# A change to a kernel

A Trainium2 kernel in Tile for eight cores. Each change is traced through the code before it is run; then its result is given, and at the end why.

## The inputs

From the reference program:

~~~python
kernel_name = 'mk_seq_preln_d1_jaxref_r8_ea5418'
~~~

The reference program's inputs, by name, type and shape, before any split over the cores:

~~~text
L0_attn_x: bfloat16 [2, 1024, 256]
L0_attn_W_K: bfloat16 [16, 128, 256]
L0_attn_W_Q: bfloat16 [16, 128, 256]
L0_attn_W_V: bfloat16 [16, 128, 256]
L0_attn_W_O: bfloat16 [256, 2048]
L0_ffn_router_weight: bfloat16 [32, 256]
L0_ffn_e_score_correction_bias: bfloat16 [32]
L0_ffn_gate_proj: bfloat16 [32, 128, 256]
L0_ffn_up_proj: bfloat16 [32, 128, 256]
L0_ffn_down_proj: bfloat16 [32, 256, 128]
L0_ffn_shared_gate: bfloat16 [256, 256]
L0_ffn_shared_up: bfloat16 [256, 256]
L0_ffn_shared_down: bfloat16 [256, 256]
~~~

## The kernel

This version passes the check below.

~~~python
import concourse.bass as bass
from concourse import mybir
from concourse.masks import make_identity
from contextlib import ExitStack
BF = mybir.dt.bfloat16
F32 = mybir.dt.float32
FH = mybir.dt.float16
ALU = mybir.AluOpType
ACTF = mybir.ActivationFunctionType
AX = mybir.AxisListType
ENG = mybir.EngineType
RG = [list(range(8))]
SCALE = 128 ** -0.5
SHIFT = -3.0
R_MIN, R_MAX = 1.7e-5, 4096.0
LAT = 0.2
class Plan:
    def __init__(self, pools, caps):
        self.ops, self.pools, self.caps = [], pools, caps
        self.writers, self.readers = {}, {}
        self.bank = {}
        self.order_dep = {}
    def op(self, eng, dur, fn, r=(), w=(), a=(), f=(), x=0.0, chain=None, bias=0.0):
        engs = eng if isinstance(eng, tuple) else (eng,)
        durs = dur if isinstance(dur, tuple) else (dur,) * len(engs)
        i = len(self.ops)
        deps = set()
        r, w = list(r), list(w)
        for t in r:
            deps |= set(self.writers.get(t, []))
        for t in w:
            deps |= set(self.readers.get(t, []))
            deps |= set(self.writers.get(t, []))
        if chain is not None:
            if chain in self.order_dep:
                deps.add(self.order_dep[chain])
            self.order_dep[chain] = i
        for t in r:
            self.readers.setdefault(t, []).append(i)
        for t in w:
            self.writers[t] = [i]
            self.readers[t] = []
        self.ops.append(dict(engs=engs, durs=durs, fn=fn, deps=deps, a=tuple(a), f=tuple(f), x=x, bias=bias, w=w))
        return i
    def run(self):
        ops = self.ops
        n = len(ops)
        succ = [[] for _ in range(n)]
        for i, o in enumerate(ops):
            for d in o["deps"]:
                succ[d].append(i)
        rank = [0.0] * n
        for i in reversed(range(n)):
            o = ops[i]
            rank[i] = min(o["durs"]) + o["x"] + max([rank[j] + (LAT if ops[j]["engs"] != o["engs"] else 0.03) for j in succ[i]], default=0.0)
        prio = [rank[i] + ops[i]["bias"] for i in range(n)]
        free = {}
        npred = [len(o["deps"]) for o in ops]
        ready = {i for i in range(n) if npred[i] == 0}
        done, start, where = {}, {}, {}
        banks = {p: {b: 0.0 for b in range(k)} for p, k in self.pools.items()}
        used = {}
        caprel = {}
        seq = []
        def est(i, e):
            o = ops[i]
            t = free.get(e, 0.0)
            for d in o["deps"]:
                same = where[d] == e
                t = max(t, done[d] + (0.0 if same and e == "P" else 0.05 if same and not ops[d]["x"] else LAT))
            for cls, _ in o["a"]:
                pool, cap = self.caps[cls]
                if not banks[pool] or used.get(cls, 0) >= cap:
                    return None
                t = max(t, min(banks[pool].values()))
            return t
        while ready:
            best = None
            cand = []
            for i in ready:
                for e, du in zip(ops[i]["engs"], ops[i]["durs"]):
                    t = est(i, e)
                    if t is not None:
                        cand.append((t, i, e, du))
            assert cand, [ops[i]["a"] for i in ready]
            pick = {}
            for t, i, e, du in cand:
                if i not in pick or t + du < pick[i][0] + pick[i][3]:
                    pick[i] = (t, i, e, du)
            cand = list(pick.values())
            t0 = min(c[0] for c in cand)
            e0 = min(cand, key=lambda c: c[0])[2]
            near = [c for c in cand if c[2] == e0 and c[0] <= t0 + 0.04]
            t, i, e, du = max(near, key=lambda c: prio[c[1]])
            o = ops[i]
            for cls, tok in o["a"]:
                free_ = banks[self.caps[cls][0]]
                b = min(free_, key=lambda k: free_[k])
                free_.pop(b)
                self.bank[tok] = b
                used[cls] = used.get(cls, 0) + 1
                caprel[tok] = cls
            start[i], done[i], where[i] = t, t + du + o["x"], e
            free[e] = t + du
            for tok in o["f"]:
                banks[self.caps[caprel[tok]][0]][self.bank[tok]] = t + du + LAT
                used[caprel[tok]] -= 1
            ready.discard(i)
            seq.append(i)
            for j in succ[i]:
                npred[j] -= 1
                if npred[j] == 0:
                    ready.add(j)
        assert len(seq) == n
        pos = {i: k for k, i in enumerate(seq)}
        for i in sorted(seq, key=lambda i: (start[i], pos[i])):
            assert all(start[d] <= start[i] for d in ops[i]["deps"])
            ops[i]["fn"](where[i]) if len(ops[i]["engs"]) > 1 else ops[i]["fn"]()
        self.start, self.done = start, done
        return max(done.values())
class Direct:
    def __init__(self, pools, caps):
        self.caps = caps
        self.free = {p: list(range(k)) for p, k in pools.items()}
        self.bank, self.cls = {}, {}
    def take(self, cls, tok):
        self.bank[tok] = self.free[self.caps[cls][0]].pop(0)
        self.cls[tok] = cls
    def give(self, tok):
        self.free[self.caps[self.cls[tok]][0]].append(self.bank[tok])
    def op(self, eng, dur, fn, r=(), w=(), a=(), f=(), x=0.0, chain=None, bias=0.0):
        for cls, tok in a:
            self.take(cls, tok)
        fn(eng[0]) if isinstance(eng, tuple) else fn()
        for tok in f:
            self.give(tok)
def input_shard_spec():
    return {}
def kernel(tc, ins, outs):
    nc = tc.nc
    x = ins["L0_attn_x"].rearrange("b t d -> (b t) d")
    out = outs[0].rearrange("b t d -> (b t) d")
    wq = ins["L0_attn_W_Q"].rearrange("h i d -> (h i) d")
    wk = ins["L0_attn_W_K"].rearrange("h i d -> (h i) d")
    wv = ins["L0_attn_W_V"].rearrange("h i d -> (h i) d")
    wo = ins["L0_attn_W_O"]
    rw = ins["L0_ffn_router_weight"]
    rb = ins["L0_ffn_e_score_correction_bias"]
    wg = ins["L0_ffn_gate_proj"].rearrange("e i d -> (e i) d")
    wu = ins["L0_ffn_up_proj"].rearrange("e i d -> (e i) d")
    wd = ins["L0_ffn_down_proj"].rearrange("e h i -> (e h) i")
    sg, su, sd = ins["L0_ffn_shared_gate"], ins["L0_ffn_shared_up"], ins["L0_ffn_shared_down"]
    V, A, G, PE = nc.vector, nc.scalar, nc.gpsimd, nc.tensor
    pid = nc.sync.partition_id()
    with ExitStack() as ctx:
        cp = ctx.enter_context(tc.sbuf_pool(name="cp", bufs=1))
        w2 = ctx.enter_context(tc.sbuf_pool(name="w2", bufs=2))
        dr = ctx.enter_context(tc.tile_pool(name="dr", bufs=1, space=bass.MemoryType.DRAM))
        pp = ctx.enter_context(tc.psum_pool(name="pp", bufs=1))
        order = ctx.enter_context(ExitStack())
        order.enter_context(tc.manual_schedule(engines={ENG.PE, ENG.Activation, ENG.DVE, ENG.Pool, ENG.SP}))
        xs = [cp.tile([128, 4, 256], BF, name=f"x{c}") for c in range(4)]
        def load_x(eng, c):
            eng.dma_start(out=xs[c][:], in_=x[c * 512:(c + 1) * 512, :].rearrange("(j p) d -> p j d", p=128))
        def loadT(name, src, rows, cols):
            t = cp.tile([128, cols // 128, rows], BF, name=name)
            nc.sync.dma_start_transpose(out=t[:], in_=src)
            return t
        load_x(A, 0)
        load_x(A, 1)
        wqT = loadT("wqT", wq[bass.ds(pid * 256, 256), :], 256, 256)
        wkT = loadT("wkT", wk[bass.ds(pid * 256, 256), :], 256, 256)
        wvT = loadT("wvT", wv[bass.ds(pid * 256, 256), :], 256, 256)
        load_x(nc.sync, 2)
        woT = loadT("woT", wo[:, bass.ds(pid * 256, 256)], 256, 256)
        load_x(nc.sync, 3)
        mine = cp.tile([128, 3072], BF, name="mine")
        nc.sync.dma_start_transpose(out=mine[:, 0:1024].rearrange("p (a r) -> p a r", a=2), in_=wg[bass.ds(pid * 512, 512), :])
        nc.sync.dma_start_transpose(out=mine[:, 1024:2048].rearrange("p (a r) -> p a r", a=2), in_=wu[bass.ds(pid * 512, 512), :])
        nc.sync.dma_start_transpose(out=mine[:, 2048:3072].rearrange("p (a r) -> p a r", a=1), in_=wd[bass.ds(pid * 1024, 1024), :])
        xo = cp.tile([128, 2, 256], BF, name="xo")
        xv = x.rearrange("(T cc rp) d -> cc rp T d", T=2, cc=2)
        for cc in range(2):
            nc.sync.dma_start(out=xo[cc * 64:(cc + 1) * 64, :, :], in_=xv[cc][bass.ds(pid * 64, 64), :, :])
        bias = cp.tile([128, 32], BF, name="bias")
        nc.sync.dma_start(out=bias[:], in_=rb.rearrange("(o e) -> o e", o=1).broadcast_to([128, 32]))
        shn = []
        for nm, src in (("sgn", sg), ("sun", su), ("sdn", sd)):
            t = cp.tile([128, 2, 256], BF, name=nm)
            A.dma_start(out=t[:], in_=src.rearrange("(a p) d -> p a d", p=128))
            shn.append(t)
        rwn = cp.tile([32, 256], BF, name="rwn")
        A.dma_start(out=rwn[:], in_=rw[:, :])
        identh = cp.tile([128, 128], FH, name="identh")
        make_identity(nc, identh[:])
        mhalf = cp.tile([128, 4], F32, name="mhalf")
        G.memset(mhalf[:], -0.5)
        shift = cp.tile([128, 1], F32, name="shift")
        G.memset(shift[:], SHIFT)
        ident = cp.tile([128, 128], BF, name="ident")
        make_identity(nc, ident[:])
        vx = []
        for c in range(4):
            t = cp.tile([128, 4, 2, 129], FH, name=f"vx{c}")
            G.memset(t[:, :, :, 128:129], 1.0)
            vx.append(t)
        identf = cp.tile([128, 128], F32, name="identf")
        tri = cp.tile([128, 8, 8], F32, name="tri")
        rwf = cp.tile([128, 2, 32], F32, name="rwf")
        biasf = cp.tile([128, 32], F32, name="biasf")
        rall = cp.tile([128, 32], F32, name="rall")
        banks = [pp.tile([128, 512], F32, name=f"bank{i}") for i in range(8)]
        NP, NS, NH, NC = 14, 3, 8, 4
        Pt = [cp.tile([128, 512], FH, name=f"P{i}") for i in range(NP)]
        sl = [cp.tile([128, 512], BF, name=f"sl{i}") for i in range(NS)]
        hht = [cp.tile([128, 512], BF, name=f"hh{i}") for i in range(NH)]
        hct = [cp.tile([128, 512], BF, name=f"hc{i}") for i in range(NC)]
        pools = {"psum": 8, "P": NP, "s": NS, "hh": NH, "hc": NC}
        caps = {"S": ("psum", 4), "z": ("psum", 3), "m": ("psum", 2), "y": ("psum", 2), "P": ("P", NP), "s": ("s", NS),
                "hh": ("hh", NH), "hc": ("hc", NC)}
        pl = Plan(pools, caps)
        def bk(tok, dt=F32):
            t = banks[pl.bank[tok]][:]
            return t if dt == F32 else t.bitcast(dt)
        def copy(e, out, in_):
            (A.copy if e == "A" else V.tensor_copy)(out, in_)
        AV = ("A", "V")
        xT = [cp.tile([128, 2, 512], FH, name=f"xT{c}") for c in range(4)]
        qT = [cp.tile([128, 2, 512], FH, name=f"qT{c}") for c in range(4)]
        kT = [cp.tile([128, 2, 512], FH, name=f"kT{c}") for c in range(4)]
        X_ARR = (2.7, 3.4, 7.0, 9.0)
        def load_op(tok, t):
            pl.op("dma", 0.0, lambda: None, w=[tok], x=t)
        for c in range(4):
            load_op(("x", c), X_ARR[c])
        for nm, t in (("wq", 6.5), ("wk", 7.5), ("wv", 8.5), ("wo", 10.0), ("mine", 15.0), ("xo", 17.0), ("sh", 9.0), ("bias", 17.0)):
            load_op(nm, t)
        def ln(c):
            st = cp.tile([128, 4, 6], F32, name=f"st{c}")
            mv = cp.tile([128, 4, 2], F32, name=f"mv{c}")
            ve = cp.tile([128, 4], F32, name=f"ve{c}")
            rs = cp.tile([128, 4], F32, name=f"rs{c}")
            xl = {}
            def app(j):
                if not xl:
                    xl["xn"] = w2.tile([128, 4, 256], FH, name="xn")
                V.tensor_scalar(out=xl["xn"][:, j, :], in0=xs[c][:, j, :], scalar1=mv[:, j, 0:1], scalar2=rs[:, j:j + 1],
                                op0=ALU.subtract, op1=ALU.mult)
            step = 1 if c == 0 else 4
            for j in range(4):
                pl.op("V", 0.335, lambda j=j: V.bn_stats(out=st[:, j, :], in_=xs[c][:, j, :]), r=[("x", c)], w=[("st", c, j)])
            for j0 in range(0, 4, step):
                js = range(j0, j0 + step)
                def agg(js=js, j0=j0):
                    for j in js:
                        V.bn_aggr(out=mv[:, j, :], in_=st[:, j, :])
                    V.tensor_scalar_add(ve[:, j0:j0 + step], mv[:, j0:j0 + step, 1], 1e-5)
                pl.op("V", 0.08 * step + 0.2, agg, r=[("st", c, j) for j in js], w=[("mv", c, j) for j in js])
                pl.op("G", 0.35 + 0.16 * step, lambda j0=j0: G.tensor_tensor(
                    out=rs[:, j0:j0 + step], in0=ve[:, j0:j0 + step], in1=mhalf[:, j0:j0 + step], op=ALU.pow),
                    r=[("mv", c, j) for j in js], w=[("rs", c, j) for j in js])
            for j in range(4):
                pl.op("V", 0.256, lambda j=j: app(j), r=[("rs", c, j), ("mv", c, j)], w=[("xn", c, j)])
            for h in range(2):
                tok = ("xTp", c, h)
                def tr(h=h, tok=tok):
                    p = bk(tok, FH)
                    for j in (2 * h, 2 * h + 1):
                        for kb in range(2):
                            PE.transpose(p[:, kb * 256 + (j % 2) * 128:kb * 256 + (j % 2 + 1) * 128], xl["xn"][:, j, kb * 128:(kb + 1) * 128], identh[:])
                pl.op("P", 0.28, tr, r=[("xn", c, 2 * h), ("xn", c, 2 * h + 1)], w=[tok], a=[("m", tok)])
                pl.op(AV, (0.5, 0.331), lambda e, h=h, tok=tok: copy(e, xT[c][:, :, h * 256:(h + 1) * 256], bk(tok, FH)[:, 0:512].rearrange("p (k t) -> p k t", k=2)),
                      r=[tok], w=[("xT", c, h)], f=[tok])
        def qkv(c, u):
            tok = ("qkv", c, u)
            xr = [("xT", c, 0), ("xT", c, 1)]
            if u < 4:
                w, dst = ((wqT, qT), (wkT, kT))[u // 2]
                h = u % 2
                def mm():
                    p = bk(tok)
                    for kb in range(2):
                        PE.matmul(p, lhsT=w[:, kb, h * 128:(h + 1) * 128], rhs=xT[c][:, kb, :], start=kb == 0, stop=kb == 1)
                pl.op("P", 0.58, mm, r=xr + [("wq", "wk")[u // 2]], w=[tok], a=[("S", tok)])
                pl.op(AV, (0.478, 0.598), lambda e: copy(e, dst[c][:, h, :], bk(tok)), r=[tok], w=[("qk"[u // 2], c, h)], f=[tok])
            else:
                def mm():
                    p = bk(tok)
                    for jj in range(2):
                        j = (u - 4) * 2 + jj
                        for kb in range(2):
                            PE.matmul(p[:, jj * 256:(jj + 1) * 256], lhsT=xT[c][:, kb, j * 128:(j + 1) * 128], rhs=wvT[:, kb, :],
                                      start=kb == 0, stop=kb == 1)
                pl.op("P", 0.6, mm, r=[xr[u - 4], "wv"], w=[tok], a=[("S", tok)])
                pl.op(AV, (0.478, 0.598), lambda e: copy(e, vx[c][:, (u - 4) * 2:(u - 3) * 2, :, 0:128],
                      bk(tok).rearrange("p (j h e) -> p j h e", j=2, h=2)), r=[tok], w=[("v", c, u - 4)], f=[tok])
        shT = [cp.tile([128, 2, 256], BF, name=f"shT{i}") for i in range(3)]
        def shared_T(i):
            tok = ("shp", i)
            def tr():
                p = bk(tok, BF)
                for a in range(2):
                    for kb in range(2):
                        PE.transpose(p[:, kb * 256 + a * 128:kb * 256 + (a + 1) * 128], shn[i][:, a, kb * 128:(kb + 1) * 128], ident[:])
            pl.op("P", 0.28, tr, r=["sh"], w=[tok], a=[("m", tok)])
            pl.op(AV, (0.478, 0.331), lambda e: copy(e, shT[i][:].rearrange("p a b -> p (a b)"), bk(tok, BF)[:, 0:512]), r=[tok], w=[("shT", i)], f=[tok])
        def router_T():
            tok = "rwp"
            def tr():
                p = bk(tok, BF)
                for kb in range(2):
                    PE.transpose(p[:, kb * 32:(kb + 1) * 32], rwn[:, kb * 128:(kb + 1) * 128], ident[0:32, 0:32])
            pl.op("P", 0.14, tr, r=["sh"], w=[tok], a=[("m", tok)])
            pl.op(AV, (0.2, 0.13), lambda e: copy(e, rwf[:].rearrange("p a b -> p (a b)"), bk(tok, BF)[:, 0:64]), r=[tok], w=["rwf"], f=[tok])
        def z_alloc(c, h, b):
            return ("z", c, h, b)
        def attn(c, h):
            bias = (12 if c % 2 == 0 else 0) + (3 if h == 0 else 0)
            units = [(c - 1, [k]) for k in range(4)] if c % 2 else []
            units += [(c, [0]), (c, [1]), (c, [2, 3])]
            started = set()
            for ui, (kc, kbs) in enumerate(units):
                tok = ("s", c, h, ui)
                q0s = [kb if kc == c else 0 for kb in kbs]
                ns = [512 - q * 128 for q in q0s]
                offs = [0] + ns[:-1]
                tot = sum(ns)
                pt = ("P", c, h, ui)
                def mm(tok=tok, kc=kc, kbs=kbs, q0s=q0s, ns=ns, offs=offs):
                    p = bk(tok)
                    for kb, q0, nn, off in zip(kbs, q0s, ns, offs):
                        PE.matmul(p[:, off:off + nn], lhsT=kT[kc][:, h, kb * 128:(kb + 1) * 128], rhs=qT[c][:, h, q0 * 128:], start=True, stop=True)
                pl.op("P", 0.00057 * tot, mm, r=[("q", c, h), ("k", kc, h)], w=[tok], a=[("S", tok)], bias=bias)
                etok = ("e", c, h, ui)
                def ex(tok=tok, pt=pt, tot=tot):
                    e = Pt[pl.bank[pt]]
                    A.activation(out=e[:, 0:tot], in_=bk(tok)[:, 0:tot], func=ACTF.Exp, scale=SCALE, bias=shift[:])
                pl.op("A", 0.04 + 0.00104 * tot, ex, r=[tok], w=[etok], a=[("P", pt)], f=[tok], chain="exp", bias=bias)
                if kc == c:
                    if len(kbs) == 2:
                        def msk(pt=pt):
                            e = Pt[pl.bank[pt]]
                            dv = e[:, 0:512].rearrange("p (a b) -> p a b", a=2)[:, :, 0:128]
                            G.affine_select(out=dv, in_=dv, compare_op=ALU.is_ge, fill=0.0, base=0, pattern=[[0, 2], [1, 128]], channel_multiplier=-1)
                        du = 0.36
                    else:
                        def msk(pt=pt):
                            e = Pt[pl.bank[pt]]
                            dv = e[:, 0:128]
                            G.affine_select(out=dv, in_=dv, compare_op=ALU.is_ge, fill=0.0, base=0, pattern=[[1, 128]], channel_multiplier=-1)
                        du = 0.24
                    pl.op("G", du, msk, r=[etok], w=[etok + ("m",)], bias=bias)
                    etok = etok + ("m",)
                for b in range(2):
                    lst = []
                    for kb, q0, off in zip(kbs, q0s, offs):
                        for qt in range(max(q0, 2 * b), 2 * b + 2):
                            lst.append((kb, qt, off + (qt - q0) * 128))
                    if not lst:
                        continue
                    zt = ("z", c, h, b)
                    first = zt not in started
                    started.add(zt)
                    def av(pt=pt, lst=lst, zt=zt, first=first, kc=kc, b=b):
                        z, e = bk(zt), Pt[pl.bank[pt]]
                        for k, (kb, qt, off) in enumerate(lst):
                            PE.matmul(z[:, (qt % 2) * 129:(qt % 2 + 1) * 129], lhsT=e[:, off:off + 128], rhs=vx[kc][:, kb, h, :],
                                      start=first and k == 0, stop=(kc == c and kb == qt), skip_group_check=True)
                    pl.op("P", 0.075 * len(lst), av, w=[zt, pt + ("use",)], r=[etok, ("v", kc, 0), ("v", kc, 1)], a=[("z", zt)] if first else [], f=[pt] if b == 1 else [],
                          chain="zalloc" if first else None, bias=bias)
            for b in range(2):
                z_evac(c, h, b)
            z_tr(c, h)
        def z_evac(c, h, b):
            zt = ("z", c, h, b)
            i = (c * 2 + h) * 4 + b * 2
            r = rall[:, i:i + 2].unsqueeze(2)
            zs = cp.tile([128, 2, 128], FH, name=f"zs{c}{h}{b}")
            zsb[(c, h, b)] = zs
            def ev():
                z = bk(zt)[:, 0:258].rearrange("p (a e) -> p a e", a=2)
                V.reciprocal(r, z[:, :, 128:129])
                V.tensor_tensor(out=zs[:], in0=z[:, :, 0:128], in1=r.to_broadcast([128, 2, 128]), op=ALU.mult)
            pl.op("V", 0.54, ev, r=[zt], w=[("zs", c, h, b)], f=[zt], bias=30)
        zsb, zTs = {}, {}
        def z_tr(c, h):
            tok = ("zp", c, h)
            zT = cp.tile([128, 512], FH, name=f"zT{c}{h}")
            zTs[(c, h)] = zT
            def tr():
                p = bk(tok, FH)
                for qt in range(4):
                    PE.transpose(p[:, qt * 128:(qt + 1) * 128], zsb[(c, h, qt // 2)][:, qt % 2, :], identh[:])
            pl.op("P", 0.28, tr, r=[("zs", c, h, 0), ("zs", c, h, 1)], w=[tok], a=[("m", tok)], bias=30)
            pl.op(AV, (0.5, 0.331), lambda e: copy(e, zT[:], bk(tok, FH)[:, 0:512]), r=[tok], w=[("zT", c, h)], f=[tok], bias=30)
        parts = [cp.tile([128, 4, 256], FH, name=f"part{c}") for c in range(4)]
        def oproj(c, hf):
            tok = ("op", c, hf)
            def mm():
                p = bk(tok)
                for q in range(2):
                    qt = hf * 2 + q
                    for h in range(2):
                        PE.matmul(p[:, q * 256:(q + 1) * 256], lhsT=zTs[(c, h)][:].rearrange("p (a f) -> p f a", f=4)[:, qt, :],
                                  rhs=woT[:, h, :], start=h == 0, stop=h == 1)
            pl.op("P", 0.62, mm, r=[("zT", c, 0), ("zT", c, 1), "wo"], w=[tok], a=[("S", tok)], bias=30)
            pl.op(AV, (0.478, 0.598), lambda e: copy(e, parts[c][:, hf * 2:hf * 2 + 2, :].rearrange("p a b -> p (a b)"), bk(tok)),
                  r=[tok], w=[("part", c, hf)], f=[tok], bias=30)
        res = [cp.tile([128, 256], FH, name=f"res{T}") for T in range(2)]
        def reduce_chunk(c):
            part = parts[c]
            dst = res[c // 2][(c % 2) * 64:(c % 2) * 64 + 64, :]
            def go():
                with tc.collective(replica_groups=RG, shared_outs=[dst], shared_ins=[part[:]], sems=1, stream=f"r{c}") as cc_:
                    (recv,) = cc_.sems
                    inc = cc_.remote_dma_broadcast_einops(dst, part[:], remote_sem=recv, reduce="R (S t) j d -> S (t j) d",
                                                          op=ALU.add)
                    cc_.wait_inc(recv, inc, acquire=[dst], acquire_for_writing=[part[:]])
            pl.op("G", 1.4, go, r=[("part", c, 0), ("part", c, 1)], w=[("res", c)], x=2.3, bias=30)
        info = [{}, {}]
        def rop(*a, **k):
            return pl.op(*a, bias=30, **k)
        def route_tiles(T):
            return dict(
                x1=cp.tile([128, 256], F32, name=f"x1_{T}"), st=cp.tile([128, 6], F32, name=f"st2{T}"),
                mv=cp.tile([128, 2], F32, name=f"mv2{T}"), ve=cp.tile([128, 1], F32, name=f"ve2{T}"),
                rs=cp.tile([128, 1], F32, name=f"rs2{T}"), xn=cp.tile([128, 256], F32, name=f"xn2{T}"),
                xnf=cp.tile([128, 2, 128], F32, name=f"xnf{T}"), xnb=cp.tile([128, 2, 128], BF, name=f"xnb{T}"),
                en=cp.tile([128, 32], F32, name=f"en{T}"), ct=cp.tile([32, 128], BF, name=f"ct{T}"),
                cB=cp.tile([128, 32, 128], BF, name=f"cB{T}"), o=cp.tile([128, 258], BF, name=f"o{T}"))
        def route(T, loaded=False):
            if not info[T]:
                info[T].update(route_tiles(T))
            x1, st, mv, ve, rs, xn, xnf, xnb, en = (info[T][k] for k in ("x1", "st", "mv", "ve", "rs", "xn", "xnf", "xnb", "en"))
            def tk(n):
                return (n, T)
            def a1():
                V.tensor_tensor(out=x1[:], in0=res[T][:], in1=xo[:, T, :], op=ALU.add)
            if not loaded:
                rop("V", 0.335, a1, r=[("res", 2 * T), ("res", 2 * T + 1), "xo"], w=[tk("x1")])
            rop("V", 0.335, lambda: V.bn_stats(out=st[:], in_=x1[:]), r=[tk("x1")], w=[tk("st2")])
            def a2():
                V.bn_aggr(out=mv[:], in_=st[:])
                V.tensor_scalar_add(ve[:], mv[:, 1:2], 1e-5)
            rop("V", 0.28, a2, r=[tk("st2")], w=[tk("mv2")])
            rop("G", 0.5, lambda: G.tensor_tensor(out=rs[:], in0=ve[:], in1=mhalf[:, 0:1], op=ALU.pow), r=[tk("mv2")], w=[tk("rs2")])
            rop("V", 0.325, lambda: V.tensor_scalar(out=xn[:], in0=x1[:], scalar1=mv[:, 0:1], scalar2=rs[:], op0=ALU.subtract, op1=ALU.mult),
                  r=[tk("rs2"), tk("mv2"), tk("x1")], w=[tk("xn2")])
            def tr():
                p = bk(tk("xn2p"))
                for kb in range(2):
                    PE.transpose(p[:, kb * 128:(kb + 1) * 128], xn[:, kb * 128:(kb + 1) * 128], identf[:])
            rop("P", 0.5, tr, r=[tk("xn2"), "identf"], w=[tk("xn2p")], a=[("m", tk("xn2p"))])
            rop("V", 0.331, lambda: V.tensor_copy(xnf[:].rearrange("p a b -> p (a b)"), bk(tk("xn2p"))[:, 0:256]), r=[tk("xn2p")], w=[tk("xnf")])
            rop(AV, (0.264, 0.331), lambda e: copy(e, xnb[:].rearrange("p a b -> p (a b)"), bk(tk("xn2p"))[:, 0:256]), r=[tk("xn2p"), tk("xnf")],
                  w=[tk("xnb")], f=[tk("xn2p")])
            def lg_():
                lg = bk(tk("lg"))[:, 0:32]
                for kb in range(2):
                    PE.matmul(lg, lhsT=xnf[:, kb, :], rhs=rwf[:, kb, :], start=kb == 0, stop=kb == 1)
            rop("P", 0.3, lg_, r=[tk("xnf"), "rwf"], w=[tk("lg")], a=[("m", tk("lg"))])
            rop("A", 0.1 if T == 0 else 2.7, lambda: A.activation(out=en[:], in_=bk(tk("lg"))[:, 0:32], func=ACTF.Exp, scale=-1.0), r=[tk("lg")], w=[tk("en")],
                  f=[tk("lg")], chain="exp" if T == 0 else None)
            gen = route_parts(T)
            for k, du in enumerate((0.95, 0.6, 0.75, 0.85, 0.85, 0.8)):
                rop("V", du, lambda: next(gen, None), r=[tk("en"), "late"], w=[tk("rp")])
            route_e(T)
        def route_parts(T):
            en = info[T]["en"]
            den = w2.tile([128, 32], F32, name="den")
            V.tensor_scalar_add(den[:], en[:], 1.0)
            sc = w2.tile([128, 32], F32, name="sc")
            V.reciprocal(sc[:], den[:])
            sb = w2.tile([128, 32], F32, name="sb")
            V.tensor_tensor(out=sb[:], in0=sc[:], in1=biasf[:], op=ALU.add)
            s4 = sb[:].rearrange("p (g a b) -> p g a b", g=8, a=2)
            mx = w2.tile([128, 8, 2], F32, name="mx")
            sm = w2.tile([128, 8, 2], F32, name="sm")
            V.tensor_tensor(out=mx[:], in0=s4[:, :, :, 0], in1=s4[:, :, :, 1], op=ALU.max)
            V.tensor_tensor(out=sm[:], in0=s4[:, :, :, 0], in1=s4[:, :, :, 1], op=ALU.add)
            yield
            g1 = w2.tile([128, 8], F32, name="g1")
            g2 = w2.tile([128, 8], F32, name="g2")
            gs = w2.tile([128, 8], F32, name="gs")
            V.tensor_tensor(out=g1[:], in0=mx[:, :, 0], in1=mx[:, :, 1], op=ALU.add)
            V.tensor_tensor(out=g2[:], in0=sm[:, :, 0], in1=sm[:, :, 1], op=ALU.max)
            V.tensor_tensor(out=gs[:], in0=g1[:], in1=g2[:], op=ALU.max)
            yield
            ga = w2.tile([128, 8, 8], F32, name="ga")
            gb = w2.tile([128, 8, 8], F32, name="gb")
            gi = gs[:].unsqueeze(2).to_broadcast([128, 8, 8])
            gj = gs[:].unsqueeze(1).to_broadcast([128, 8, 8])
            V.tensor_tensor(out=ga[:], in0=gj, in1=gi, op=ALU.is_gt)
            V.tensor_tensor(out=gb[:], in0=gj, in1=gi, op=ALU.is_equal)
            V.tensor_tensor(out=gb[:], in0=gb[:], in1=tri[:], op=ALU.mult)
            V.tensor_tensor(out=ga[:], in0=ga[:], in1=gb[:], op=ALU.add)
            yield
            rk = w2.tile([128, 8], F32, name="rk")
            V.tensor_reduce(out=rk[:], in_=ga[:], axis=AX.X, op=ALU.add)
            gm = w2.tile([128, 8], F32, name="gm")
            V.tensor_scalar(out=gm[:], in0=rk[:], scalar1=3.5, scalar2=None, op0=ALU.is_lt)
            ms = w2.tile([128, 8, 4], F32, name="ms")
            V.tensor_tensor(out=ms[:], in0=sb[:].rearrange("p (g e) -> p g e", g=8),
                            in1=gm[:].unsqueeze(2).to_broadcast([128, 8, 4]), op=ALU.mult)
            msf = ms[:].rearrange("p g e -> p (g e)")
            V.tensor_scalar_add(msf, msf, 0.0)
            yield
            m8 = w2.tile([128, 8], F32, name="m8")
            V.max(out=m8[:], in_=msf)
            mr = w2.tile([128, 32], F32, name="mr")
            V.match_replace(out=mr[:], in_to_replace=m8[:], in_values=msf, imm_value=-3e38)
            w = w2.tile([128, 32], F32, name="w")
            V.tensor_scalar(out=w[:], in0=mr[:], scalar1=-2e38, scalar2=None, op0=ALU.is_lt)
            V.tensor_tensor(out=w[:], in0=w[:], in1=sc[:], op=ALU.mult)
            yield
            ws = w2.tile([128, 1], F32, name="ws")
            V.tensor_reduce(out=ws[:], in_=w[:], axis=AX.X, op=ALU.add)
            V.tensor_scalar_add(ws[:], ws[:], 1e-20)
            V.reciprocal(ws[:], ws[:])
            cb = w2.tile([128, 32], BF, name="cb")
            V.tensor_scalar(out=cb[:], in0=w[:], scalar1=ws[:], scalar2=2.5, op0=ALU.mult, op1=ALU.mult)
            info[T].update(cb=cb)
        def route_e(T):
            ct, cB = info[T]["ct"], info[T]["cB"]
            tok = ("ctp", T)
            rop("P", 0.07, lambda: PE.transpose(bk(tok, BF)[0:32, 0:128], info[T]["cb"][:], ident[:]), r=[("rp", T)], w=[tok], a=[("m", tok)])
            rop("V", 0.131, lambda: V.tensor_copy(ct[:], bk(tok, BF)[0:32, 0:128]), r=[tok], w=[("ct", T)], f=[tok])
            if T == 0:
                cd = dr.tile([1, 4096], BF, name="cd")
                rop("SP", 0.1, lambda: nc.sync.dma_start(out=cd[:].rearrange("o (e t) -> (o e) t", e=32), in_=ct[:]), r=[("ct", T)], w=[("cd", T)], x=2.0)
                rop("SP", 0.1, lambda: nc.sync.dma_start(out=cB[:].rearrange("p e t -> p (e t)"), in_=cd[:].broadcast_to([128, 4096])),
                      r=[("cd", T)], w=[("cB", T, R) for R in range(8)], x=5.0)
                return
            for R in range(8):
                tk = ("cBp", T, R)
                def sel(R=R, tk=tk):
                    for e in range(4):
                        PE.matmul(bk(tk)[:, e * 128:(e + 1) * 128], lhsT=ident[0:32, R * 4 + e:R * 4 + e + 1].to_broadcast([32, 128]),
                                  rhs=ct[:], start=True, stop=True)
                pl.op("P", 0.27, sel, r=[("ct", T)], w=[tk], a=[("S", tk)])
                pl.op(AV, (0.478, 0.598), lambda e, R=R, tk=tk: copy(e, cB[:, R * 4:(R + 1) * 4, :].rearrange("p e t -> p (e t)"), bk(tk)),
                      r=[tk], w=[("cB", T, R)], f=[tk])
        gw = [cp.tile([128, 8, 1024], BF, name=f"gw{i}") for i in range(3)]
        def gather_w(i):
            with tc.collective(replica_groups=RG, shared_outs=[gw[i][:]], sems=1, stream=f"w{i}") as cc_:
                (recv,) = cc_.sems
                inc = cc_.remote_dma_broadcast_einops(gw[i][:], mine[:, i * 1024:(i + 1) * 1024], remote_sem=recv, repeat="R p f -> S p R f")
                cc_.wait_inc(recv, inc, acquire=[gw[i][:]])
        def ffn_step(T, R):
            ne = 2 if R is None else 4
            n = ne * 128
            xnb = info[T]["xnb"]
            gt, ut, st_ = ("g", T, R), ("u", T, R), ("sl", T, R)
            wr = [("shT", 0), ("shT", 1), ("shT", 2)] if R is None else [("gw", 0), ("gw", 1), ("gw", 2)]
            def half(tok, si):
                def mm():
                    dst = bk(tok)
                    for e in range(ne):
                        for kb in range(2):
                            lw = shT[si][:, kb, e * 128:(e + 1) * 128] if R is None else \
                                gw[si][:, R, kb * 512 + e * 128:kb * 512 + (e + 1) * 128]
                            PE.matmul(dst[:, e * 128:(e + 1) * 128], lhsT=lw, rhs=xnb[:, kb, :], start=kb == 0, stop=kb == 1)
                return mm
            pl.op("P", 0.135 * ne, half(gt, 0), r=[("xnb", T)] + wr, w=[gt], a=[("S", gt)], chain="ffng")
            def silu():
                A.activation(out=sl[pl.bank[st_]][:, 0:n], in_=bk(gt)[:, 0:n], func=ACTF.Silu)
            hht_, hct_ = ("hh", T, R), ("hc", T, R)
            def mul():
                V.tensor_tensor(out=hht[pl.bank[hht_]][:, 0:n], in0=sl[pl.bank[st_]][:, 0:n], in1=bk(ut)[:, 0:n], op=ALU.mult)
            def cmul():
                V.tensor_tensor(out=hct[pl.bank[hct_]][:], in0=hht[pl.bank[hht_]][:],
                                in1=info[T]["cB"][:, R * 4:(R + 1) * 4, :].rearrange("p e t -> p (e t)"), op=ALU.mult)
            pl.op("A", 0.06 + 0.0008 * n, silu, r=[gt], w=[st_], a=[("s", st_)], f=[gt],
                  chain="exp" if T == 0 else None)
            pl.op("P", 0.135 * ne, half(ut, 1), r=[("xnb", T)] + wr, w=[ut], a=[("S", ut)], chain="ffng")
            pl.op("V", 0.07 + 0.00104 * n, mul, r=[st_, ut], w=[hht_], a=[("hh", hht_)], f=[ut, st_])
            ht = ("hh", T, R)
            if R is not None:
                ht = ("hc", T, R)
                pl.op("V", 0.335, cmul, r=[hht_, ("cB", T, R)], w=[ht], a=[("hc", hct_)], f=[hht_])
            yt = ("y", T)
            def down():
                y = bk(yt)[:, 0:256]
                hc = hht[pl.bank[hht_]] if R is None else hct[pl.bank[hct_]]
                for e in range(ne):
                    rhs = shT[2][:, e, :] if R is None else gw[2][:, R, e * 256:(e + 1) * 256]
                    PE.matmul(y, lhsT=hc[:, e * 128:(e + 1) * 128], rhs=rhs, start=R is None and e == 0, stop=R == 7 and e == ne - 1)
            pl.op("P", 0.15 * ne, down, r=[ht] + wr, w=[yt], a=[("y", yt)] if R is None else [], f=[ht], chain="ffnd")
        oalls = [cp.tile([128, 8, 258 if T == 0 else 256], BF, name=f"oall{T}") for T in range(2)]
        def flag_rows():
            f1, f2, cnt = (w2.tile([128, n], F32, name=nm) for nm, n in (("f1", 32), ("f2", 32), ("cnt", 1)))
            V.tensor_scalar(out=f1[:], in0=rall[:], scalar1=R_MAX, scalar2=None, op0=ALU.is_le)
            V.scalar_tensor_tensor(out=f2[:], in0=rall[:], scalar=R_MIN, in1=f1[:], op0=ALU.is_ge, op1=ALU.mult)
            V.tensor_reduce(out=cnt[:], in_=f2[:], axis=AX.X, op=ALU.add)
            V.tensor_scalar(out=info[0]["o"][:, 256:258], in0=cnt[:].to_broadcast([128, 2]), scalar1=31.5, scalar2=None, op0=ALU.is_lt)
        onesb = cp.tile([128, 1], BF, name="onesb")
        G.memset(onesb[:], 1.0)
        flagi = cp.tile([1, 1], mybir.dt.int32, name="flagi")
        flagm = cp.tile([128, 1], BF, name="flagm")
        def flag_sum():
            pl.op("V", 0.1, lambda: V.tensor_reduce(out=flagm[:], in_=oalls[0][:, :, 256], axis=AX.X, op=ALU.max), r=[("oall", 0)], w=["flagm"])
            pl.op("P", 0.07, lambda: PE.matmul(bk("flagp")[0:1, 0:1], lhsT=flagm[:], rhs=onesb[:], start=True, stop=True),
                  r=["flagm"], w=["flagp"], a=[("m", "flagp")])
            pl.op("V", 0.1, lambda: V.tensor_copy(flagi[:], bk("flagp")[0:1, 0:1]), r=["flagp"], w=["flagi"], f=["flagp"])
        def finish(T):
            o, oall = info[T]["o"], oalls[T]
            n = oall.shape[2]
            def fin():
                V.tensor_tensor(out=o[:, 0:256], in0=bk(("y", T))[:, 0:256], in1=info[T]["x1"][:], op=ALU.add)
            pl.op("V", 0.335, fin, r=[("y", T), ("x1", T)], w=[("o", T)], f=[("y", T)])
            def gat():
                with tc.collective(replica_groups=RG, shared_outs=[oall[:]], sems=1, stream=f"o{T}") as cc_:
                    (recv,) = cc_.sems
                    inc = cc_.remote_dma_broadcast_einops(oall[:], o[:, 0:n], remote_sem=recv, repeat="R p f -> S p R f")
                    cc_.wait_inc(recv, inc, acquire=[oall[:]])
            pl.op("G", 0.8, gat, r=[("o", T)] + (["flag"] if T == 0 else []), w=[("oall", T)], x=2.5)
            def st():
                ov = out.rearrange("(T cc R p) d -> T cc p R d", T=2, cc=2, R=8)
                for cc in range(2):
                    eng = nc.sync if cc == 0 or T == 0 else A
                    eng.dma_start(out=ov[T, cc], in_=oall[cc * 64:(cc + 1) * 64, :, 0:256])
            pl.op("SP", 0.2, st, r=[("oall", T)], w=[("out", T)], x=2.0)
        def identf_op():
            make_identity(nc, identf[:])
        def late_op():
            G.memset(tri[:], 1.0)
            G.affine_select(out=tri[:], in_=tri[:], compare_op=ALU.is_gt, fill=0.0, base=0,
                            pattern=[[1, 8], [-1, 8]], channel_multiplier=0)
            G.tensor_copy(biasf[:], bias[:])
        for c in range(4):
            ln(c)
            for u in (0, 2, 1, 3, 4, 5):
                qkv(c, u)
            if c == 0:
                pl.op("G", 0.8, lambda: gather_w(0), r=["mine"], w=[("gw", 0)], x=6.5)
                pl.op("G", 0.4, identf_op, w=["identf"])
                pl.op("G", 0.6, late_op, r=["bias"], w=["late"])
                for i in range(3):
                    shared_T(i)
                router_T()
            for h in range(2):
                attn(c, h)
            oproj(c, 0)
            oproj(c, 1)
            reduce_chunk(c)
            if c < 2:
                pl.op("G", 0.8, lambda c=c: gather_w(c + 1), r=["mine", ("res", c)], w=[("gw", c + 1)], x=6.5)
            if c % 2:
                route(c // 2)
        pl.op("V", 0.7, flag_rows, r=[("zs", c, h, b) for c in range(4) for h in range(2) for b in range(2)], w=["flag"])
        GROUPS = [None] + list(range(8))
        for T in range(2):
            for R in GROUPS:
                ffn_step(T, R)
            finish(T)
            if T == 0:
                flag_sum()
        pl.run()
        order.close()
        def accv(t):
            return info[t // 8]["cB"][:].rearrange("p e t -> p (e t)").bitcast(F32)[:, (t % 8) * 256:(t % 8 + 1) * 256]
        def head_pass(hd):
            def bank(cls, tok, dt=F32):
                pl.take(cls, tok)
                return bk(tok, dt)
            for i, (src, dst) in enumerate(((wq, wqT), (wk, wkT), (wv, wvT))):
                nc.sync.dma_start(out=shn[i][:, 0, :], in_=src[bass.ds(hd * 128, 128), :])
                p = bank("m", "w", BF)
                for kb in range(2):
                    PE.transpose(p[:, kb * 128:(kb + 1) * 128], shn[i][:, 0, kb * 128:(kb + 1) * 128], ident[:])
                V.tensor_copy(dst[:, :, 0:128], p[:, 0:256].rearrange("p (k i) -> p k i", k=2))
                pl.give("w")
            nc.sync.dma_start(out=shn[0][:, 1, :].rearrange("p (a f) -> p a f", a=2),
                              in_=wo[:, bass.ds(hd * 128, 128)].rearrange("(a p) f -> p a f", a=2))
            p = bank("m", "w", BF)
            for a in range(2):
                PE.transpose(p[:, a * 128:(a + 1) * 128], shn[0][:, 1, a * 128:(a + 1) * 128], ident[:])
            V.tensor_copy(woT[:, 0, :], p[:, 0:256])
            pl.give("w")
            for c in range(4):
                for w, dst in ((wqT, qT), (wkT, kT)):
                    p = bank("S", "q")
                    for kb in range(2):
                        PE.matmul(p, lhsT=w[:, kb, 0:128], rhs=xT[c][:, kb, :], start=kb == 0, stop=kb == 1)
                    V.tensor_copy(dst[c][:, 0, :], p)
                    pl.give("q")
                p = bank("S", "q")
                for j in range(4):
                    for kb in range(2):
                        PE.matmul(p[:, j * 128:(j + 1) * 128], lhsT=xT[c][:, kb, j * 128:(j + 1) * 128], rhs=wvT[:, kb, 0:128],
                                  start=kb == 0, stop=kb == 1)
                V.tensor_copy(vx[c][:, :, 0, 0:128], p.rearrange("p (j e) -> p j e", j=4))
                pl.give("q")
            mx, nm, rc = rall[:, 0:2], rall[:, 2:3], rall[:, 3:4]
            for t in range(16):
                b, qt = divmod(t, 8)
                nk = qt + 1
                nb = (nk + 3) // 4
                lq = qT[2 * b + qt // 4][:, 0, (qt % 4) * 128:(qt % 4 + 1) * 128]
                sp = []
                for i in range(nb):
                    n = min(4, nk - 4 * i) * 128
                    p = bank("S", ("s", i))
                    PE.matmul(p[:, 0:n], lhsT=lq, rhs=kT[2 * b + i][:, 0, 0:n], start=True, stop=i < nb - 1, skip_group_check=True)
                    sp.append((p, n))
                p, n = sp[-1]
                PE.matmul(p[:, n - 128:n], lhsT=ident[:], rhs=hct[0][:, 0:128], start=False, stop=True, skip_group_check=True)
                for i, (p, n) in enumerate(sp):
                    V.tensor_reduce(out=mx[:, i:i + 1], in_=p[:, 0:n], axis=AX.X, op=ALU.max)
                if nb == 2:
                    V.tensor_tensor(out=mx[:, 0:1], in0=mx[:, 0:1], in1=mx[:, 1:2], op=ALU.max)
                V.tensor_scalar(out=nm, in0=mx[:, 0:1], scalar1=-SCALE, scalar2=None, op0=ALU.mult)
                for i, (p, n) in enumerate(sp):
                    A.activation(out=Pt[i][:, 0:n], in_=p[:, 0:n], func=ACTF.Exp, scale=SCALE, bias=nm)
                    pl.give(("s", i))
                p = bank("m", "t", FH)
                for kb in range(nk):
                    PE.transpose(p[:, kb * 128:(kb + 1) * 128], Pt[kb // 4][:, (kb % 4) * 128:(kb % 4 + 1) * 128], identh[:])
                for i, (_, n) in enumerate(sp):
                    V.tensor_copy(Pt[2 + i][:, 0:n], p[:, i * 512:i * 512 + n])
                pl.give("t")
                z = bank("z", "z")
                for kb in range(nk):
                    PE.matmul(z[:, 0:129], lhsT=Pt[2 + kb // 4][:, (kb % 4) * 128:(kb % 4 + 1) * 128], rhs=vx[2 * b + kb // 4][:, kb % 4, 0, :],
                              start=kb == 0, stop=kb == nk - 1)
                V.reciprocal(rc, z[:, 128:129])
                V.tensor_scalar(out=Pt[4][:, 0:128], in0=z[:, 0:128], scalar1=rc, scalar2=None, op0=ALU.mult)
                pl.give("z")
                p = bank("m", "t", FH)
                PE.transpose(p[:, 0:128], Pt[4][:, 0:128], identh[:])
                V.tensor_copy(Pt[5][:, 0:128], p[:, 0:128])
                pl.give("t")
                p = bank("S", "o")
                PE.matmul(p[:, 0:256], lhsT=Pt[5][:, 0:128], rhs=woT[:, 0, :], start=True, stop=True)
                V.tensor_tensor(out=accv(t), in0=accv(t), in1=p[:, 0:256], op=ALU.add)
                pl.give("o")
        pl = Direct(pools, caps)
        unsafe = nc.values_load(flagi[:], min_val=0, max_val=1024)
        with tc.If(unsafe > 0):
            G.memset(hct[0][:, 0:128], 0.0)
            G.affine_select(out=hct[0][:, 0:128], in_=hct[0][:, 0:128], compare_op=ALU.is_ge, fill=-1e30, base=0,
                            pattern=[[-1, 128]], channel_multiplier=1)
            for t in range(16):
                V.tensor_copy(accv(t), xs[t // 4][:, t % 4, :])
            with tc.For_i(0, 16, 1) as hd:
                head_pass(hd)
            x1d = dr.tile([2048, 256], F32, name="x1d")
            for b in range(2):
                nc.sync.dma_start(out=x1d[b * 1024:(b + 1) * 1024, :].rearrange("(t p) d -> p t d", p=128),
                                  in_=info[b]["cB"][:].rearrange("p e t -> p (e t)").bitcast(F32).rearrange("p (t d) -> p t d", t=8))
            with tc.For_i(0, 16, 1) as t:
                nc.sync.dma_start(out=info[1]["x1"][:], in_=x1d[bass.ds(t * 128, 128), :])
                route(1, loaded=True)
                for R in GROUPS:
                    ffn_step(1, R)
                V.tensor_tensor(out=info[1]["o"][:, 0:256], in0=bk(("y", 1))[:, 0:256], in1=info[1]["x1"][:], op=ALU.add)
                pl.give(("y", 1))
                nc.sync.dma_start(out=out[bass.ds(t * 128, 128), :], in_=info[1]["o"][:, 0:256])
~~~

## The check

Each version is built for the chip and then run in the instruction-level simulator with its race detector on. The run must end, and the outputs must be finite and agree with the reference within bounds. A version can fail by a data race, a semaphore race, a deadlock, NaN or inf, wrong values, a read of memory that it has not written, or a refusal by the build. The simulator fills memory that was never written with NaN and refuses most reads of bytes that still belong to an earlier tile. Tile gives a tile its slot at its first write; tiles of one tag take their slots in the order in which the code first writes them, while other ready work may be reordered; a deadlock over slots is found when the kernel is built. The race detector takes semaphore waits and drains, with what follows from them, as order. Queue order serves between TensorE's matmuls and transposes, except in the row-tile case below; on another engine it does not order a compute instruction's write after an earlier compute instruction's read, whatever the distance. It also counts as data races, when nothing orders them, two engines on one PSUM bank and 32-partition quadrant, reads included; two matmuls from different row tiles of one tiling mode into one bank and quadrant; and two Pool instructions in which different Q7 cores both read or both write the same 16 partitions, the cores being counted from each operand's start partition. A wait on an engine's compute instruction covers its earlier compute instructions. Most reads of SBUF or PSUM bytes last written under another tensor's name are refused, padding included.

## Change 1, to the kernel above

~~~diff
--- before.py
+++ after.py
@@ -11,7 +11,7 @@
 ENG = mybir.EngineType
 RG = [list(range(8))]
 SCALE = 128 ** -0.5
-SHIFT = -3.0
+SHIFT = -30.0
 R_MIN, R_MAX = 1.7e-5, 4096.0
 LAT = 0.2
 class Plan:
~~~

### Trace

1. There is one hunk. `SHIFT = -3.0` becomes `SHIFT = -30.0`. It touches the constant that `G.memset(shift[:], SHIFT)` puts into the [128,1] F32 tile `shift`, and through it the bias of the Exp in `attn`. No shape, bank, tag, index or semaphore changes.

2. Who writes and reads `shift`? The memset fills all 128 partitions, and the only reader is `A.activation(out=e[:, 0:tot], in_=bk(tok)[:, 0:tot], func=ACTF.Exp, scale=SCALE, bias=shift[:])`. -30.0 is exact in fp32. The Trainium skill on ScalarE gives func(scale * in + bias), so each weight is exp(s - 30), with s the scaled score. The operand is legal and its order unchanged.

3. Can the destination hold the result? `Pt` tiles are FH, that is fp16. The smallest fp16 subnormal is about 6.0e-8, and half of it about 3.0e-8. exp(-30) is about 9.4e-14. A weight rounds to something nonzero only when s exceeds about 30 - 17.3 = 12.7. With -3 the same s = 0 gave 0.0498, comfortably normal.

4. Are scores of 12.7 likely in every row? The passing constants help: `R_MAX = 4096.0` asks for a row sum of at least 2.44e-4, and `R_MIN = 1.7e-5` for at most about 58800. If the fast path was the one in use at SHIFT -3, query row 0 of each sequence, with a single key, had s between about -5.3 and 14. For nonzero weights under -30 every row would need a key above 12.7. With layer-normed x and ordinary projections, scores of a few units are expected. Input values are not printed, so this is an estimate, but a strong one.

5. First trip, c=0, h=0, ui=0: s - 30 is near -30, `Pt` receives 0 in essentially every element, and the mask leaves it 0. The `av` matmul uses `vx` with 1.0 in column 128, so z columns 0:128 and 128 are sums of zeros. PSUM then holds 0.0 for numerator and denominator of query row 0.

6. The evacuation is `V.reciprocal(r, z[:, :, 128:129])`, then a multiply by r. 1/0 is inf in `rall`; 0 * inf is NaN in the fp16 tile `zs`. Middle trip c=1, h=1 has seven units, but summing more zeros still gives zero. The last trip c=3, h=1 does the same. No epsilon is added before the reciprocal.

7. Does a guard stop this? `flag_rows` compares `rall` with R_MAX: inf <= 4096 gives f1 = 0, inf >= R_MIN gives 1, the product is 0. cnt falls below 31.5, and o[:, 256:258] becomes 1. The gather copies it, `flag_sum` takes a max over eight ranks and sums 128 partitions, so `flagi` can be 128, within `max_val=1024`. `tc.If(unsafe > 0)` is therefore entered.

8. Does the slow path rebuild the output from finite data? `accv(t)` overwrites cB with xs: 8 tiles * 256 * 4 bytes = 8192 bytes, the whole of 32 * 128 * 2. `head_pass` rewrites q, k, v, and reads `xT`, which never depended on the shift. It subtracts the row max, so each sum is at least about 1. The mask fill -1e30 times SCALE stays finite and Exp gives 0. `route(1, loaded=True)` and `ffn_step` rewrite their tiles. The final rows could therefore be finite and right.

9. Does that cancel step 6? The guard acts after the main schedule. By then inf is in `rall` and NaN has passed through `zs`, the transposes, `parts`, the reduction, `x1`, the router and a first store to `out`. The transpose is a matmul against identity, so NaN also spreads across rows. The fallback repairs only the final contents, not the values met on the way.

10. Ordering: the tile accesses before the If are unchanged, so no race, bank conflict or slot cycle arises there. The If body is built in both versions; only its execution is new. Its PSUM takes and gives pair up, for instance ("s", 0), ("s", 1), "t", "z", "o".

11. Weighing: the division by zero in `z_evac` is met first, on every schedule, long before `flagi` is loaded. If intermediate values are held to be finite, the run stops there with inf or NaN. The residual chance is that only final outputs are judged, in which case the fallback may carry the version through. The forecast is non-finite values on the way.

Verdict before the run: it produces NaN or inf (chance of passing: 33 in 100).

### Result

The version produced NaN or inf.

~~~text
concourse.bass_interp.WorkerFailure: Worker process crashed during simulation: 1 (exit code 1), 2 (exit code 1), 3 (exit code 1), 4 (exit code 1), 5 (exit code 1), 6 (exit code 1), 7 (exit code 1), 8 (exit code 1)
Worker 1 raised bass_rust.NonfiniteError: rall_168 has 32768 nonfinite elements, 100%
(The other workers' errors are in this exception's `raised`, and on stderr.)
~~~

## Trying a fix

Step 6 found it: `rall_168` is the `rall` it fills with 1/0. Its 128 * 32 is 4096, and 32768 is eight times that, likely all cores. The repair keeps SHIFT, holds the weights in BF's wider exponent range, and scales R_MIN and R_MAX by exp(27).

~~~diff
--- before.py
+++ after.py
@@ -13,5 +13,5 @@
 SCALE = 128 ** -0.5
 SHIFT = -30.0
-R_MIN, R_MAX = 1.7e-5, 4096.0
+R_MIN, R_MAX = 9.05e6, 2.17e15
 LAT = 0.2
 class Plan:
@@ -334,5 +334,5 @@
                 etok = ("e", c, h, ui)
                 def ex(tok=tok, pt=pt, tot=tot):
-                    e = Pt[pl.bank[pt]]
+                    e = Pt[pl.bank[pt]][:].bitcast(BF)
                     A.activation(out=e[:, 0:tot], in_=bk(tok)[:, 0:tot], func=ACTF.Exp, scale=SCALE, bias=shift[:])
                 pl.op("A", 0.04 + 0.00104 * tot, ex, r=[tok], w=[etok], a=[("P", pt)], f=[tok], chain="exp", bias=bias)
@@ -340,5 +340,5 @@
                     if len(kbs) == 2:
                         def msk(pt=pt):
-                            e = Pt[pl.bank[pt]]
+                            e = Pt[pl.bank[pt]][:].bitcast(BF)
                             dv = e[:, 0:512].rearrange("p (a b) -> p a b", a=2)[:, :, 0:128]
                             G.affine_select(out=dv, in_=dv, compare_op=ALU.is_ge, fill=0.0, base=0, pattern=[[0, 2], [1, 128]], channel_multiplier=-1)
@@ -346,5 +346,5 @@
                     else:
                         def msk(pt=pt):
-                            e = Pt[pl.bank[pt]]
+                            e = Pt[pl.bank[pt]][:].bitcast(BF)
                             dv = e[:, 0:128]
                             G.affine_select(out=dv, in_=dv, compare_op=ALU.is_ge, fill=0.0, base=0, pattern=[[1, 128]], channel_multiplier=-1)
@@ -363,5 +363,5 @@
                     started.add(zt)
                     def av(pt=pt, lst=lst, zt=zt, first=first, kc=kc, b=b):
-                        z, e = bk(zt), Pt[pl.bank[pt]]
+                        z, e = bk(zt), Pt[pl.bank[pt]][:].bitcast(BF)
                         for k, (kb, qt, off) in enumerate(lst):
                             PE.matmul(z[:, (qt % 2) * 129:(qt % 2 + 1) * 129], lhsT=e[:, off:off + 128], rhs=vx[kc][:, kb, h, :],
~~~

exp(-30) is normal in BF, so `z` stays nonzero and the reciprocals are near 1e13, inside the scaled bounds; the fallback stays off as before. Tile sizes and order are unchanged, and `qkv` already mixes BF with FH in a matmul. The new risk is rounding: BF weights keep three bits fewer, which could move a near-tied expert choice or miss a bound. Numerator and denominator share the rounding, so passing is likelier than not. Chance of passing: 80 in 100.

The patched version passed the check.

The run confirms that the patch cures the fault for the check with `SHIFT` kept at -30.0; it was not run on a chip. It gives up three mantissa bits per weight in `attn`. "likely all cores" is false: the line is worker 1's, and 128 × 2 × 128 is the operand `r.to_broadcast([128, 2, 128])`. "the fallback stays off as before" is not shown, and no run tested the scaled bounds alone. "near 1e13" fits only rows with few keys: with scores near 0, a row of 1024 keys has a reciprocal near 1e10, which is still inside the scaled bounds.

## Why change 1 failed

A constant softmax shift cancels between numerator and denominator only while the weights that make up a row's sum are still represented in the tile that stores them. Here they all rounded to zero, so the sum in column 128 was zero and its reciprocal in `rall` was inf. The destination's exponent range therefore decides the case, as the FH type of `Pt` and the unguarded `V.reciprocal` show. A single weight of 6.0e-8, summed as stored, would have kept a row's reciprocal finite, though not accurate. Before the change, `SHIFT = -3.0` protected these lines: a weight at s = 0 was normal in fp16.

On a chip. Only the checker objects to this; by the code and the pages no harm to the result on a chip follows (not run).

The trace in hindsight. The forecast was right, and step 6 decided it. Step 4 rested on estimated scores, since the inputs are not printed; the 100% bears the estimate out for the 256 rows of the evacuation that was reported. Recounted and correct: 2.44e-4, 58800, 12.7, −5.3 to 14, 8192 bytes, seven units. Step 9's "so NaN also spreads across rows" is unproven: the Trainium skill gives the identity form of the transpose, and no run shows how NaN passes through it. The reported stop names `rall`, so the NaN that steps 6 and 9 carry on through `zs` is not shown by the run either. Step 10's "only its execution is new" is a guess: no run shows whether the passing kernel entered the If. The result settles step 11's doubt, because an intermediate tile is judged. Whether the fallback restores `out` in the simulator stays open, since the patched version's pass does not show whether it ran.

To carry over. When a constant softmax shift changes, compute the shifted exponential in the dtype of its destination and ask whether a weight can overflow it, and whether a row's sum can reach zero before an unguarded reciprocal. Where, as in the patch, the weights are held in a wider exponent range, bounds on that reciprocal, such as `R_MIN` and `R_MAX`, have to move with the shift if the fallback is to stay off. A fallback that later rewrites the output does not keep this check from stopping on the intermediate inf.
